# Memory-bank value product moved from fp32 operands to split fp16 operands, with the staging buffer, load order and evacuation changed to match

A Trainium2 kernel in raw Bass, reviewed for correctness before it was run.

## The reference

~~~python
import numpy as np
import jax
import jax.numpy as jnp
def _softmax(x, axis=-1):
    return jax.nn.softmax(x, axis=axis)
def _gelu(x):
    return jax.nn.gelu(x, approximate=True)
def _silu(x):
    return jax.nn.silu(x)
def _sigmoid(x):
    return jax.nn.sigmoid(x)
def _layernorm(x, axis=-1, eps=1e-05):
    m = jnp.mean(x, axis=axis, keepdims=True)
    v = jnp.var(x, axis=axis, keepdims=True)
    return (x - m) / jnp.sqrt(v + eps)
def _scatter_add(tgt, idx, src, axis=0):
    return tgt.at[idx].add(src)
def _segment_sum(src, seg, n):
    return jax.ops.segment_sum(src, seg, n)
kernel_name = 'mk_perceiver_d1_seqx_r4_1cd5a0'
def setup_inputs(seed: int=0):
    np.random.seed(seed)
    _w = jnp.asarray
    def _rec_inputs():
        import jax
        import jax.numpy as jnp
        _rk = jax.random.key(seed)
        x = -0.0002928 + 1 * jax.random.normal(jax.random.fold_in(_rk, 1), (4, 64, 256), jnp.float32)
        _lenS = 64 - jax.random.randint(jax.random.fold_in(_rk, 7), (4,), 0, max(1, 64 // 4) + 1, jnp.int32)
        _lenS2 = 1024 - jax.random.randint(jax.random.fold_in(_rk, 8), (4,), 0, max(1, 1024 // 4) + 1, jnp.int32)
        _ctx_512P = jax.random.normal(jax.random.fold_in(_rk, 11), (4, 16, 128), jnp.float32)
        _ctx_512c = jax.random.dirichlet(jax.random.fold_in(_rk, 511), 0.3 * jnp.ones((16,), jnp.float32), (4, 1024))
        _ctx_512t = jnp.einsum('bsk,bkd->bsd', _ctx_512c, _ctx_512P)
        _ctx_512t = _ctx_512t * jax.lax.rsqrt(jnp.mean(jnp.square(_ctx_512t)) + 1e-12) * 0.953939
        ctx_512 = -1.52775e-05 + 0.999936 * (_ctx_512t + 0.3 * jax.random.normal(jax.random.fold_in(_rk, 611), (4, 1024, 128), jnp.float32))
        return (x, ctx_512)
    x, ctx_512 = _rec_inputs()
    def _L0_xattn_setup():
        import jax, jax.numpy as jnp
        import numpy as np
        NUM_HEADS = 16
        HEAD_DIM = 64
        Q_DIM = 256
        KV_DIM = 128
        INNER = NUM_HEADS * HEAD_DIM
        key = jax.random.key(seed)
        ks = jax.random.split(key, 7)
        B, N, M = (32, 128, 512)
        q = jax.random.normal(ks[0], (B, N, Q_DIM), dtype=jnp.float32)
        kv = jax.random.normal(ks[1], (B, M, KV_DIM), dtype=jnp.float32)
        Wq = jax.random.normal(ks[2], (Q_DIM, INNER), dtype=jnp.float32) / np.sqrt(Q_DIM)
        Wk = jax.random.normal(ks[3], (KV_DIM, INNER), dtype=jnp.float32) / np.sqrt(KV_DIM)
        Wv = jax.random.normal(ks[4], (KV_DIM, INNER), dtype=jnp.float32) / np.sqrt(KV_DIM)
        Wo = jax.random.normal(ks[5], (INNER, Q_DIM), dtype=jnp.float32) / np.sqrt(INNER)
        bo = jax.random.normal(ks[6], (Q_DIM,), dtype=jnp.float32) * 0.01
        return {'q': q, 'kv': kv, 'Wq': Wq, 'Wk': Wk, 'Wv': Wv, 'Wo': Wo, 'bo': bo}
    _L0_xattn_all = _L0_xattn_setup()
    _L0_xattn_in = {k: v for k, v in _L0_xattn_all.items() if k in ('Wq', 'Wk', 'Wv', 'Wo', 'bo')}
    del _L0_xattn_all
    def _L0_attn_setup():
        import jax, jax.numpy as jnp
        import numpy as np
        import math
        IN_FEATURES = 256
        OUT_FEATURES = 256
        N_BANK = 2048
        N_LAYER = 12
        N_EMBD = 256
        key = jax.random.key(seed)
        kq, kk, kv = jax.random.split(key, 3)
        q = jax.random.normal(kq, (4, 512, IN_FEATURES), dtype=jnp.float32)
        k = 0.02 * jax.random.normal(kk, (N_BANK, IN_FEATURES), dtype=jnp.float32)
        v_std = 2.0 / N_LAYER / math.sqrt(N_EMBD)
        v = v_std * jax.random.normal(kv, (N_BANK, OUT_FEATURES), dtype=jnp.float32)
        return {'q': q, 'k': k, 'v': v}
    _L0_attn_all = _L0_attn_setup()
    _L0_attn_in = {k: v for k, v in _L0_attn_all.items() if k in ('k', 'v')}
    del _L0_attn_all
    def _L0_ffn_setup():
        import jax, jax.numpy as jnp
        import numpy as np
        DIM = 256
        NUM_EXPERTS = 8
        HIDDEN = 1024
        CAP_FACTOR = 2.0
        B, S = (4, 512)
        key = jax.random.key(seed)
        ks = jax.random.split(key, 6)
        scale_r = 1.0 / np.sqrt(DIM)
        scale_1 = 1.0 / np.sqrt(DIM)
        scale_2 = 1.0 / np.sqrt(HIDDEN)
        return {'x': jax.random.normal(ks[0], (B, S, DIM), dtype=jnp.float32), 'router_w': jax.random.uniform(ks[1], (NUM_EXPERTS, DIM), jnp.float32, -scale_r, scale_r), 'w1': jax.random.uniform(ks[2], (NUM_EXPERTS, DIM, HIDDEN), jnp.float32, -scale_1, scale_1), 'b1': jax.random.uniform(ks[3], (NUM_EXPERTS, HIDDEN), jnp.float32, -scale_1, scale_1), 'w2': jax.random.uniform(ks[4], (NUM_EXPERTS, HIDDEN, DIM), jnp.float32, -scale_2, scale_2), 'b2': jax.random.uniform(ks[5], (NUM_EXPERTS, DIM), jnp.float32, -scale_2, scale_2)}
    _L0_ffn_all = _L0_ffn_setup()
    _L0_ffn_in = {k: v for k, v in _L0_ffn_all.items() if k in ('router_w', 'w1', 'b1', 'w2', 'b2')}
    del _L0_ffn_all
    return {'x': x, 'ctx_512': ctx_512, 'L0_xattn_Wq': _L0_xattn_in['Wq'], 'L0_xattn_Wk': _L0_xattn_in['Wk'], 'L0_xattn_Wv': _L0_xattn_in['Wv'], 'L0_xattn_Wo': _L0_xattn_in['Wo'], 'L0_xattn_bo': _L0_xattn_in['bo'], 'L0_attn_k': _L0_attn_in['k'], 'L0_attn_v': _L0_attn_in['v'], 'L0_ffn_router_w': _L0_ffn_in['router_w'], 'L0_ffn_w1': _L0_ffn_in['w1'], 'L0_ffn_b1': _L0_ffn_in['b1'], 'L0_ffn_w2': _L0_ffn_in['w2'], 'L0_ffn_b2': _L0_ffn_in['b2']}
def reference(x, ctx_512, L0_xattn_Wq, L0_xattn_Wk, L0_xattn_Wv, L0_xattn_Wo, L0_xattn_bo, L0_attn_k, L0_attn_v, L0_ffn_router_w, L0_ffn_w1, L0_ffn_b1, L0_ffn_w2, L0_ffn_b2):
    import jax
    import jax.numpy as jnp
    def _L0_xattn_ref(q, kv, Wq, Wk, Wv, Wo, bo):
        import jax, jax.numpy as jnp
        import numpy as np
        NUM_HEADS = 16
        HEAD_DIM = 64
        Q_DIM = 256
        KV_DIM = 128
        INNER = NUM_HEADS * HEAD_DIM
        B, N, _ = q.shape
        M = kv.shape[1]
        scale = HEAD_DIM ** (-0.5)
        qh = (q @ Wq).reshape(B, N, NUM_HEADS, HEAD_DIM).transpose(0, 2, 1, 3)
        kh = (kv @ Wk).reshape(B, M, NUM_HEADS, HEAD_DIM).transpose(0, 2, 1, 3)
        vh = (kv @ Wv).reshape(B, M, NUM_HEADS, HEAD_DIM).transpose(0, 2, 1, 3)
        scores = jnp.einsum('bhnd,bhmd->bhnm', qh, kh) * scale
        attn = jax.nn.softmax(scores, axis=-1)
        out = jnp.einsum('bhnm,bhmd->bhnd', attn, vh)
        out = out.transpose(0, 2, 1, 3).reshape(B, N, INNER)
        return out @ Wo + bo
    def _L0_attn_ref(q, k, v):
        import jax, jax.numpy as jnp
        import numpy as np
        import math
        IN_FEATURES = 256
        OUT_FEATURES = 256
        N_BANK = 2048
        N_LAYER = 12
        N_EMBD = 256
        scores = jnp.einsum('btd,nd->btn', q, k)
        sqrt_n = jnp.sqrt(jnp.asarray(scores.shape[-1], scores.dtype))
        norm = jnp.linalg.norm(scores, axis=-1, keepdims=True)
        gated = jax.nn.gelu(scores / norm * sqrt_n, approximate=False)
        return jnp.einsum('btn,no->bto', gated, v)
    def _L0_ffn_ref(x, router_w, w1, b1, w2, b2):
        import jax, jax.numpy as jnp
        import numpy as np
        DIM = 256
        NUM_EXPERTS = 8
        HIDDEN = 1024
        CAP_FACTOR = 2.0
        B, S = (4, 512)
        Bz, Sz, Dz = x.shape
        E = router_w.shape[0]
        capacity = max(1, int(Sz * CAP_FACTOR / E) + 1)
        scores = jax.nn.softmax(jnp.einsum('bsd,ed->bse', x, router_w), axis=-1)
        scores_t = jnp.swapaxes(scores, 1, 2)
        gate_vals, sel_idx = jax.lax.top_k(scores_t, capacity)
        b_idx = jnp.arange(Bz)[:, None, None]
        tokens = x[b_idx, sel_idx]
        h = jnp.einsum('becd,edh->bech', tokens, w1) + b1[None, :, None, :]
        h = jax.nn.gelu(h, approximate=False)
        y = jnp.einsum('bech,ehd->becd', h, w2) + b2[None, :, None, :]
        gated = y * gate_vals[..., None]
        out = jnp.zeros_like(x).at[b_idx, sel_idx].add(gated)
        return out
    x = x + _L0_xattn_ref(_layernorm(x, axis=-1), ctx_512, L0_xattn_Wq, L0_xattn_Wk, L0_xattn_Wv, L0_xattn_Wo, L0_xattn_bo)
    x = x + _L0_attn_ref(_layernorm(x, axis=-1), L0_attn_k, L0_attn_v)
    x = x + _L0_ffn_ref(_layernorm(x, axis=-1), L0_ffn_router_w, L0_ffn_w1, L0_ffn_b1, L0_ffn_w2, L0_ffn_b2)
    return x
_drawn_inputs = setup_inputs
def setup_inputs(seed=0):
    import zlib
    import numpy as np
    out = dict(_drawn_inputs(seed))
    spreads = {}
    factors = {'L0_xattn_bo': 6.072, 'L0_ffn_b1': 8.0, 'L0_ffn_b2': 8.0}
    for name, (base, spread) in spreads.items():
        noise = np.random.default_rng([zlib.crc32(name.encode()), seed]).standard_normal(out[name].shape)
        drawn = base * np.exp(spread * noise) if base else spread * noise
        out[name] = jnp.asarray(drawn.astype(out[name].dtype))
    for name, factor in factors.items():
        out[name] = (out[name] * factor).astype(out[name].dtype)
    return out
~~~

## The kernel before

This version passed the check below.

Parts that the change does not touch are left out, as marked.

~~~python
from contextlib import ExitStack
import concourse.bass as bass
from concourse import mybir
F32 = mybir.dt.float32
I32 = mybir.dt.int32
F16 = mybir.dt.float16
ALU = mybir.AluOpType
ACT = mybir.ActivationFunctionType
AX = mybir.AxisListType
P = 128
BANK = 512
EPS = 1e-5
PSCALE = 256.0
WSCALE = 256.0
PARTS = ((0, 0), (0, 1), (1, 0))
def perceiver_kernel(nc, x, ctx_in, wq, wk, wv, wo, bo, bank_k, bank_v, router_w, w1, b1, w2, b2, out):
    B, SEQ, D = x.shape
    KEYS, CD = ctx_in.shape[1:]
    INNER = wq.shape[1]
    HD = 64
    H = INNER // HD
    NBANK = bank_k.shape[0]
    E, _, HID = w1.shape
    CAP = int(SEQ * 2.0 / E) + 1
    TOK = B * SEQ
    NJ = TOK // P
    DC = D // P
    KC = KEYS // P
    MC = INNER // P
    NB = NBANK // P
    HC = HID // P
    TPB = H * SEQ // P
    TILES = B * TPB
    GT = 4
    GROUPS = TILES // GT
    SLOTS = 2 * CAP
    AS = NJ * SLOTS
    RING = 4
    with ExitStack() as stack:
        def sb(name, shape, dt=F32):
            return stack.enter_context(nc.sbuf_tensor(name, shape, dt))
        def sem(name):
            return stack.enter_context(nc.semaphore(name))
        x_sb = sb("x_sb", [P, NJ, D])
        xn = sb("xn", [P, NJ, D])
        x1 = sb("x1", [P, NJ, D])
        xT = sb("xT", [P, DC, TOK])
        bo_bc = sb("bo_bc", [P, D])
        region_a = sb("region_a", [P, 4096])
        wk_sb = sb("wk_sb", [P, INNER])
        region_w = sb("region_w", [P, MC * CD])
        ctx_in32 = sb("ctx_in32", [P, 2, KC, CD])
        wv_sb = sb("wv_sb", [P, INNER])
        wo_sb = sb("wo_sb", [P, MC, D])
        region_q = sb("region_q", [P, 4096])
        region_c = sb("region_c", [P, 4096])
        region_x = sb("region_x", [P, 2 * KEYS])
        region_p = sb("region_p", [P, 3 * KEYS])
        region_t = sb("region_t", [P, 8192])
        region_0 = sb("region_0", [P, 4096])
        region_1 = sb("region_1", [P, 4096])
        region_k = sb("region_k", [P, 4096])
        v_sb = sb("v_sb", [P, NB, D])
        ident = sb("ident", [P, P])
        rw_sb = sb("rw_sb", [E, D])
        rwT = sb("rwT", [P, DC, E])
        b1_sb = sb("b1_sb", [E * HC, P])
        b1T = sb("b1T", [P, E * HC])
        earlier = sb("earlier", [P, SEQ])
        later = sb("later", [P, SEQ])
        slot_no = sb("slot_no", [P, NJ, AS])
        count17 = sb("count17", [P, CAP], I32)
        bn6 = sb("bn6", [P, NJ, 6])
        mv = sb("mv", [P, NJ, 2])
        vare = sb("vare", [P, NJ])
        rstd = sb("rstd", [P, NJ])
        mhalf = sb("mhalf", [P, 1])
        unread = sb("unread", [P, 1])
# ... lines 79 to 95 left out
        oT = region_a[:, :].rearrange("p (h t) -> p h t", h=H)
        x2 = x_sb
        wkT = region_w[:, :].rearrange("p (m d) -> p m d", m=MC)
        aT = region_w[:, :].rearrange("p (m t) -> p m t", m=MC)
        rb = wk_sb[:, 0:BANK]
        def halves(region, n=None):
            return region.bitcast(F16).rearrange("p (w n) -> p w n", w=2)
        qt = halves(region_q[:, :]).rearrange("p w (b h s) -> p w b h s", b=B, h=H)
        ctx_sb = halves(region_c[:, :]).rearrange("p w (b c d) -> p w b c d", b=B, c=KC)
        ctxT = halves(region_x[:, :]).rearrange("p w (n k) -> p w n k", n=2)
        w1_split = halves(region_a[:, :]).rearrange("p w (n c h) -> p w n c h", n=2, c=DC)
        probs = region_p[:, :].rearrange("p (n k) -> p n k", n=3)
        b2_bc = region_p[0:AS, 0:E * D].rearrange("p (e d) -> p e d", e=E)
        pT = halves(region_t[:, :]).rearrange("p w (n c q) -> p w n c q", n=2, c=KC)
        act_bank = region_q[:, :].rearrange("p (j n) -> p j n", j=NJ)
        actT = region_t[:, 4096:8192].rearrange("p (j i t) -> p j i t", j=NJ, i=NB)
        k_sb = region_1[:, :].rearrange("p (i d) -> p i d", i=NB)
        kT = halves(region_k[:, :]).rearrange("p w (c n) -> p w c n", c=DC)
        squares = region_x[:, :]
        xT_split = halves(wk_sb[:, BANK:BANK + DC * TOK]).rearrange("p w (c t) -> p w c t", c=DC)
        rings = [region_0, region_1, region_c, region_q]
        w1_sb = [r[:, 0:2048].rearrange("p (c n) -> p c n", c=DC) for r in rings]
        w2_sb = [r[:, 2048:4096].rearrange("p (m d) -> p m d", m=HC) for r in rings]
        at = 0
        def carve(n):
            nonlocal at
            at += n
            return region_k[:, at - n:at]
        own = carve(NJ * E * SLOTS // 2).bitcast(F16).rearrange("p (j e s) -> p j e s", j=NJ, e=E)
        xgT = halves(carve(DC * E * AS)).rearrange("p w (c e s) -> p w c e s", c=DC, e=E)
        gated = carve(2 * NJ * AS).rearrange("p (n j s) -> p n j s", n=2, j=NJ)
        gatedT = carve(2 * TOK)[0:AS, :].rearrange("p (n t) -> p n t", n=2)
        y_sb = region_t[0:AS, 0:2 * D].rearrange("p (n d) -> p n d", n=2)
        h_in = region_t[:, 1024:1024 + 2 * HC * AS].rearrange("p (n m s) -> p n m s", n=2, m=HC)
        h_act = region_t[:, 4096:4096 + 2 * HC * AS].rearrange("p (n m s) -> p n m s", n=2, m=HC)
        fin = region_t[:, 6144:6144 + NJ * D].rearrange("p (j d) -> p j d", j=NJ)
        xn_split = halves(region_t[:, 2 * D:2 * D + NJ * D]).rearrange("p w (j d) -> p w j d", j=NJ)
        h_split = halves(region_t[:, 2560:2560 + 2 * HC * AS]).rearrange("p w (n m s) -> p w n m s", n=2, m=HC)
        w2_split = [halves(r).rearrange("p w (m d) -> p w m d", m=HC)
                    for r in (ctx_in32[:, :, :, :].rearrange("p n c d -> p (n c d)"),
                              wo_sb[:, :, :].rearrange("p m d -> p (m d)"), region_x[:, :])]
        ps = stack.enter_context(nc.psum_tensor("ps", [P, 2, 4 * BANK], F32))
# ... lines 138 to 144 left out
        ctx_ld = [sem(f"ctx{b}_in") for b in range(B)]
        rw_in, b1_in, b2_in, k_in, v_in = (sem(f"{n}_in") for n in ("rw", "b1", "b2", "k", "v"))
        w1_in = [sem(f"w1_slot{n}_in") for n in range(RING)]
        w2_in = [sem(f"w2_slot{n}_in") for n in range(RING)]
# ... lines 149 to 153 left out
        rstd_ok = sem("rstd_ok")
        normed = sem("normed")
        turned = sem("turned")
        turn_act = sem("turn_act")
        turn_dve = sem("turn_dve")
        wkT_ps, wkT_ok = sem("wkT_ps"), sem("wkT_ok")
        xT_ps, xT_ok = sem("xT_ps"), sem("xT_ok")
        small_ps, small_ok = sem("small_ps"), sem("small_ok")
        ctx_hi = sem("ctx_hi")
        ctx_lo = sem("ctx_lo")
        x1T_hi = sem("x1T_hi")
        gather_dve = sem("gather_dve")
        w1_hi = sem("w1_hi")
        w1_lo = sem("w1_lo")
        w2_hi, w2_lo = sem("w2_hi"), sem("w2_lo")
        xn_hi, xn_lo = sem("xn_hi"), sem("xn_lo")
        hid_split = sem("hid_split")
        q_ps = sem("q_ps")
        qk_ps, qk_hi, qk_lo = sem("qk_ps"), sem("qk_hi"), sem("qk_lo")
        q_act = sem("q_act")
        q_dve = sem("q_dve")
        scored = sem("scored")
        maxed = sem("maxed")
        exped = sem("exped")
        recip = sem("recip")
        misc_ps = sem("misc_ps")
        misc_act = sem("misc_act")
        pv_ps = sem("pv_ps")
        attended = sem("attended")
        wo_ps = sem("wo_ps")
        x1_ok = sem("x1_ok")
# ... lines 185 to 190 left out
        gelued = sem("gelued")
        actT_ps = sem("actT_ps")
        actT_act = sem("actT_act")
        actT_dve = sem("actT_dve")
        bank_out = sem("bank_out")
        x2_ok = sem("x2_ok")
        x2T_ps = sem("x2T_ps")
        x2T_ok = sem("x2T_ok")
# ... lines 199 to 218 left out
        SETUP = 2
        extras = {TPB * b + 3: ("ctx", b + 1) for b in range(B - 1)}
        extras.update({TILES - 7 + q: ("k", q) for q in range(4)})
        STEPS = TILES + 2
# ... lines 223 to 237 left out
        MISC_ORDER = [("r", 0), ("r", 1), ("r", 2), ("r", 3), ("r", 4), ("v", 0), ("v", 1), ("r", 5), ("r", 6), ("r", 7)]
        misc_no = {key: n for n, key in enumerate(MISC_ORDER)}
        SPREAD_LAST = [E - 7, E - 4, E - 1]
# ... lines 241 to 245 left out
        def _(sp):
            def expert(e):
                n = e % RING
                if e < RING:
                    if n == 1:
                        sp.wait_ge(turned, odd("k", 3) + 1)
                    if n == 2:
                        sp.wait_ge(pv_ps, GROUPS)
                    if n == 3:
                        sp.wait_ge(actT_ps, 4 * NJ)
                else:
                    sp.wait_ge(w1_lo, 2 * (e - RING + 1))
                sp.dma_start(w1_sb[n], w1[e].rearrange("(c p) n -> p c n", p=P)).then_inc(w1_in[n], 16)
                if e >= RING:
                    sp.wait_ge(w2_lo, e - RING + 1)
                sp.dma_start(w2_sb[n], w2[e].rearrange("(m p) d -> p m d", p=P)).then_inc(w2_in[n], 16)
            sp.dma_start(x_sb[:, :, :], x.rearrange("(j b) s d -> (b s) j d", j=NJ)).then_inc(x_in, 16)
            wq_v = wq.rearrange("(c p) n -> p c n", p=P)
            sp.dma_start(wq_sb[:, :, 0:BANK], wq_v[:, :, 0:BANK]).then_inc(wq_in[0], 16)
            sp.dma_start(wk_sb[:, :], wk).then_inc(wk_in, 16)
            ctx_v = ctx_in.rearrange("b (p c) d -> b p c d", c=KC)
            sp.dma_start(ctx_in32[:, 0], ctx_v[0]).then_inc(ctx_ld[0], 16)
            sp.dma_start(rw_sb[:, :], router_w).then_inc(rw_in, 16)
            sp.dma_start(b1_sb[:, :], b1.rearrange("e (m p) -> (e m) p", p=P)).then_inc(b1_in, 16)
            sp.dma_start(wq_sb[:, :, BANK:INNER], wq_v[:, :, BANK:INNER]).then_inc(wq_in[1], 16)
            sp.dma_start(bo_bc[:, :], bo.rearrange("(a d) -> a d", a=1).to_broadcast([P, D])).then_inc(bo_in, 16)
            sp.dma_start(ctx_in32[:, 1], ctx_v[1]).then_inc(ctx_ld[1], 16)
            sp.dma_start(wv_sb[:, :], wv).then_inc(wv_in, 16)
            sp.dma_start(wo_sb[:, :, :], wo.rearrange("(m p) d -> p m d", p=P)).then_inc(wo_in, 16)
            sp.dma_start(k_sb, bank_k.rearrange("(p i) d -> p i d", i=NB)).then_inc(k_in, 16)
            sp.dma_start(v_sb[:, :, :], bank_v.rearrange("(p i) d -> p i d", i=NB)).then_inc(v_in, 16)
            expert(0)
            for b in range(2, B):
                sp.wait_ge(ctx_lo, b - 1)
                sp.wait_ge(turned, 2 if b == 2 else odd("ctx", b - 2) + 1)
                sp.dma_start(ctx_in32[:, b % 2], ctx_v[b]).then_inc(ctx_ld[b], 16)
            expert(1)
            sp.wait_ge(turned, odd("p", TILES - 1) + 1)
            sp.dma_start(b2_bc, b2.rearrange("(a e) d -> a e d", a=1).to_broadcast([AS, E, D])).then_inc(b2_in, 16)
            expert(2)
            for e in range(RING - 1, E):
                expert(e)
            out_v = out.rearrange("(j b) s d -> j (b s) d", j=NJ)
            for j in range(NJ):
                sp.wait_ge(fin_ok, j + 1)
                sp.dma_start(out_v[j], fin[:, j]).then_inc(out_done, 16)
            sp.wait_ge(out_done, 16 * NJ)
        @block.gpsimd
        def _(pool):
            steps = 0
            def link(ins):
                nonlocal steps
                steps += 1
                ins.then_inc(pool_step, 1)
                pool.wait_ge(pool_step, steps)
            def power():
                pool.tensor_tensor(rstd[:, lo:hi], vare[:, lo:hi], mhalf[:, 0:1].to_broadcast([P, hi - lo]),
                                   ALU.pow).then_inc(rstd_ok, 1)
            link(pool.memset(mhalf[:, :], -0.5))
            link(pool.memset(ident[:, :], 0.0))
            pool.affine_select(out=ident[:, :], in_=ident[:, :], compare_op=ALU.not_equal, fill=1.0,
                               base=0, pattern=[[-1, P]], channel_multiplier=1).then_inc(consts, 1)
            lo, hi = 0, NJ
            pool.wait_ge(var_ok, 1)
            power()
            def context_lo(b):
                pool.wait_ge(ctx_hi, b + 1)
                pool.tensor_tensor(ctx_sb[:, 1, b], ctx_in32[:, b % 2], ctx_sb[:, 0, b], ALU.subtract).then_inc(ctx_lo, 1)
            def second_lo(e):
                pool.wait_ge(w2_hi, e + 1)
                pool.tensor_tensor(w2_split[e % 3][:, 1], w2_sb[e % RING], w2_split[e % 3][:, 0],
                                   ALU.subtract).then_inc(w2_lo, 1)
            context_lo(0)
            pool.wait_ge(bo_in, 16)
            pool.wait_ge(x_in, 16)
            for j in range(NJ):
                pool.tensor_tensor(x1[:, j], x_sb[:, j], bo_bc[:, :], ALU.add).then_inc(resid, 1)
            for m, sign in ((earlier, 1), (later, -1)):
                link(pool.memset(m[:, :], 1.0))
                for n in range(P // SEQ):
                    rows = m[n * SEQ:(n + 1) * SEQ, :]
                    link(pool.affine_select(out=rows, in_=rows, compare_op=ALU.is_gt, fill=0.0,
                                            base=0, pattern=[[-sign, SEQ]], channel_multiplier=sign))
            link(pool.iota(count17[:, :], pattern=[[1, CAP]], base=0, channel_multiplier=0))
            link(pool.memset(slot_no[:, :, :], -1.0))
            for j in range(NJ):
                for n in range(2):
                    at_ = j * SLOTS + n * CAP
                    link(pool.tensor_copy(slot_no[64 * n:64 * n + 64, j, at_:at_ + CAP], count17[64 * n:64 * n + 64, :]))
            pool.sem_inc(consts, 1)
            for b in range(1, B):
                context_lo(b)
            n = 1
            for j, kind in ((0, "ln"), (0, "bank"), (1, "ln"), (1, "bank"), (0, "ln"), (1, "ln")):
                lo, hi = j, j + 1
                n += 1
                if kind == "ln":
                    pool.wait_ge(var_ok, n)
                    power()
                    if n == 4:
                        second_lo(0)
                        second_lo(1)
                else:
                    pool.wait_ge(var_ok, n)
                    pool.tensor_tensor(rnorm[:, lo:hi], msq[:, lo:hi], mhalf[:, 0:1], ALU.pow).then_inc(rstd_ok, 1)
            for e in range(2, E):
                second_lo(e)
        @block.tensor
        def _(pe):
# ... lines 355 to 440 left out
            def attend(k, c):
                b = k * GT // TPB
                if c == 0:
                    pe.wait_ge(turn_dve, odd("p", GT * k + GT - 1) + 1)
                    pe.wait_ge(ctx_lo, b + 1)
                    if k:
                        pe.wait_ge(attended, k)
                for cw, pw in PARTS:
                    mm = pe.matmul(bank(1, PV), ctx_sb[:, cw, b, c], pT[:, pw, k % 2, c, :],
                                   start=(c == 0 and cw + pw == 0), stop=(c == KC - 1 and cw == 1))
                if c == KC - 1:
                    mm.then_inc(pv_ps, 1)
            def values(j, half):
                if j == 0 and half == 0:
                    pe.wait_ge(wv_in, 16)
                if half == 0:
# ... lines 457 to 488 left out
            def bank_scores(j, c, parts):
# ... lines 490 to 496 left out
                for xw, kw in parts:
                    for n in range(4):
                        mm = pe.matmul(bank(j, n), xT_split[:, xw, c, j * P:(j + 1) * P],
                                       kT[:, kw, c, n * BANK:(n + 1) * BANK],
                                       start=(c == 0 and xw + kw == 0), stop=(c == DC - 1 and xw == 1))
                if c == DC - 1 and parts[-1] == PARTS[-1]:
                    mm.then_inc(bank_ps, 1)
            def turn_bank(j):
                pe.wait_ge(gelued, j + 1)
                for u in range(4):
                    for n in range(4):
                        i = 4 * u + n
                        mm = pe.transpose(bank(j, u)[:, n * P:(n + 1) * P], act_bank[:, j, i * P:(i + 1) * P], ident[:, :])
                    mm.then_inc(actT_ps, 1)
            def bank_values(j, chunks):
                pe.wait_ge(v_in, 16)
                pe.wait_ge(actT_act, 2 * j + 2)
                pe.wait_ge(actT_dve, 2 * j + 2)
                for i in chunks:
                    mm = pe.matmul(bank(j, 0)[:, 0:D], actT[:, j, i, :], v_sb[:, i, :], start=(i == 0), stop=(i == NB - 1))
                if chunks[-1] == NB - 1:
                    mm.then_inc(bank_out, 1)
            def turn_x2(j):
                pe.wait_ge(normed, 2 * NJ + j + 1)
                for c in range(DC):
                    mm = pe.transpose(bank(j, 1)[:, c * P:(c + 1) * P], xn[:, j, c * P:(c + 1) * P], ident[:, :])
                mm.then_inc(x2T_ps, 1)
            def router(j):
                pe.wait_ge(x2T_ok, j + 1)
                for c in range(DC):
                    mm = pe.matmul(bank(j, 1)[:, D:D + E], xT[:, c, j * P:(j + 1) * P], rwT[:, c, :],
                                   start=(c == 0), stop=(c == DC - 1))
                mm.then_inc(logit_ps, 1)
            def spread_prob(j):
                pe.wait_ge(prob_ok, j + 1)
# ... lines 532 to 546 left out
            def expert_up(e, slots):
# ... lines 548 to 554 left out
                for m in range(HC):
                    hid = bank(0, 2 * (e % 2) + m // 4)
                    for c in range(DC):
                        for ww, xw in PARTS:
                            mm = pe.matmul(hid[:, (m % 4) * AS + slots.start:(m % 4) * AS + slots.stop],
                                           w1_split[:, ww, e % 2, c, m * P:(m + 1) * P], xgT[:, xw, c, e, slots],
                                           start=(c == 0 and ww + xw == 0), stop=(c == DC - 1 and ww == 1))
                    if m % 4 == 3 and slots.stop == AS:
                        mm.then_inc(hid_ps, 1)
            def turn_gated(e):
# ... lines 565 to 570 left out
            def expert_down(e):
                pe.wait_ge(w2_lo, e + 1)
                pe.wait_ge(hid_split, 2 * (e + 1))
                if e:
                    pe.wait_ge(y_ok, e)
                for ww, hw in PARTS:
                    for m in range(HC):
                        mm = pe.matmul(bank(1, 1)[0:AS, 0:D], h_split[:, hw, e % 2, m, :], w2_split[e % 3][:, ww, m, :],
                                       start=(m == 0 and ww + hw == 0), stop=(m == HC - 1 and ww == 1))
                mm.then_inc(y_ps, 1)
            def mix(e):
# ... lines 582 to 674 left out
        def _(act):
            def copy_turned(u, dst, scale=None):
                act.wait_ge(turned, u + 1)
                if scale:
                    act.mul(dst, bank(1, u % 2), scale).then_inc(turn_act, 1)
                else:
                    act.copy(dst, bank(1, u % 2)).then_inc(turn_act, 1)
            def context_hi(b):
                act.wait_ge(ctx_ld[b], 16)
                act.copy(ctx_sb[:, 0, b], ctx_in32[:, b % 2]).then_inc(ctx_hi, 1)
            qk_banks = [bank(0, 2), bank(0, 3), bank(0, 0), bank(0, 1)] + [bank(1, n) for n in (TURN0, TURN1, PV, MISC)]
            def qk_hi_part(n):
# ... lines 687 to 689 left out
            act.wait_ge(xT_ps, 1)
            act.copy(xT[:, :, :], bank(0, 2)).then_inc(xT_ok, 1)
            act.wait_ge(wkT_ps, 1)
            act.copy(wkT[:, 0:4, :], bank(1, 2)).then_inc(wkT_ok, 1)
            act.wait_ge(q_ps, 1)
            act.copy(qhT[:, 0:2, :], bank(0, 0)).then_inc(q_act, 1)
            for half in range(2):
                copy_turned(half, ctxT[:, 0, 0, half * BANK:(half + 1) * BANK])
            for n in range(4):
                qk_hi_part(n)
            act.wait_ge(q_ps, 3)
            act.copy(qhT[:, 4:6, :], bank(1, PV)).then_inc(q_act, 1)
            context_hi(0)
            def misc_copy(key, dst):
# ... lines 704 to 706 left out
                else:
                    act.copy(dst, bank(1, MISC)).then_inc(misc_act, 1)
            def x1_turned(j):
                act.wait_ge(x1T_ps, j + 1)
                act.copy(xT_split[:, 0, :, j * P:(j + 1) * P], bank(1, MISC, D)).then_inc(x1T_hi, 1)
            def recip_copy(k):
                if k:
                    act.wait_ge(attended, k)
                misc_copy(("r", k), rb)
            for g in range(STEPS):
                if g >= 2:
                    q = g - 2
                    if q % GT == 0 and q // GT >= 2:
                        act.wait_ge(pv_ps, q // GT - 1)
                    for half in range(2):
# ... lines 722 to 729 left out
                if g == 1:
                    for n in range(4, 8):
                        qk_hi_part(n)
                if g >= 6 and (g - 6) % GT == 0:
                    recip_copy((g - 6) // GT)
                if g in extras:
# ... lines 736 to 740 left out
                            copy_turned(even("k", n) + half, kT[:, 0, half, n * BANK:(n + 1) * BANK])
                    if kind == "ctx":
                        context_hi(n)
                if g in (23, 24):
                    misc_copy(("v", g - 23), aT[:, 4 * (g - 23):4 * (g - 23) + 4, :])
                if g == 29:
                    x1_turned(0)
            def bank_norm(j):
                act.wait_ge(bank_ps, j + 1)
                act.activation(squares, ps[:, j, :], ACT.Square, accum_out=ssq[:, j:j + 1]).then_inc(squared, 1)
            def bank_gelu(j):
                act.wait_ge(squared, j + 1)
                act.wait_ge(rstd_ok, (3, 5)[j])
                act.activation(act_bank[:, j, :], ps[:, j, :], ACT.Gelu, scale=rnorm[:, j:j + 1]).then_inc(gelued, 1)
            def bank_turned(j):
                for u in range(2):
                    act.wait_ge(actT_ps, 4 * j + u + 1)
                    act.copy(actT[:, j, 4 * u:4 * u + 4, :], bank(j, u)).then_inc(actT_act, 1)
            def x2_turned(j):
                act.wait_ge(x2T_ps, j + 1)
                act.copy(xT[:, :, j * P:(j + 1) * P], bank(j, 1, D)).then_inc(x2T_ok, 1)
            def tokens_hi(j):
                act.wait_ge(normed, 2 * NJ + j + 1)
                act.copy(xn_split[:, 0, j, :], xn[:, j, :]).then_inc(xn_hi, 1)
            def router_exp(j):
                act.wait_ge(lmax_ok, j + 1)
                act.activation(lexp[:, j, :], bank(j, 1)[:, D:D + E], ACT.Exp, bias=lmax[:, j:j + 1],
                               accum_out=lsum[:, j:j + 1]).then_inc(lexp_ok, 1)
            def gathered(j):
                for c in range(DC):
                    act.wait_ge(gather_ps, 2 * (DC * j + c) + 1)
                    act.copy(xgT[:, 0, c, :, j * SLOTS:(j + 1) * SLOTS],
                             bank(j, 2 * c)[:, 0:E * SLOTS].rearrange("p (e s) -> p e s", e=E)).then_inc(gather_act, 1)
            def first_hi(e):
# ... lines 775 to 783 left out
            def second_hi(e):
                act.wait_ge(w2_in[e % RING], 16 * (e // RING + 1))
                if e == 0:
                    act.wait_ge(turned, odd("ctx", B - 1) + 1)
                    act.wait_ge(ctx_lo, B)
                elif e == 1:
                    act.wait_ge(wo_ps, NJ)
                elif e == 2:
                    act.wait_ge(own_ok, NJ)
                else:
                    act.wait_ge(y_ps, e - 2)
                act.copy(w2_split[e % 3][:, 0], w2_sb[e % RING]).then_inc(w2_hi, 1)
            bank_norm(0)
            recip_copy(GROUPS - 1)
            bank_gelu(0)
            bank_turned(0)
            for half in range(2):
                act.wait_ge(vp_ps, half + 1)
                act.copy(aT[:, 4 * half:4 * half + 4, :], bank(1, half)).then_inc(vp_out, 1)
            first_hi(0)
            first_hi(1)
# ... lines 805 to 819 left out
            for e in range(E):
                act.wait_ge(gatedT_ps, e + 1)
                if e >= 2:
                    act.wait_ge(mixed, e - 1)
                act.copy(gatedT[:, e % 2, :], bank(1, 0)[0:AS, 0:TOK]).then_inc(gatedT_ok, 1)
                for half in range(2):
                    act.wait_ge(hid_in, 2 * e + half + 1)
# ... lines 827 to 834 left out
        def _(dve):
            steps = 0
            def link(ins):
                nonlocal steps
                steps += 1
                ins.then_inc(dve_step, 1)
                dve.wait_ge(dve_step, steps)
            def lo_part(dst, hi, src, scale=None):
                if scale:
                    return dve.scalar_tensor_tensor(out=dst, in0=src, scalar=scale, in1=hi, op0=ALU.mult,
                                                    op1=ALU.subtract)
                return dve.tensor_tensor(dst, src, hi, ALU.subtract)
            def lo_turned(u, split, scale=None):
                dve.wait_ge(turn_act, u + 1)
                lo_part(split(1), split(0), bank(1, u % 2), scale).then_inc(turn_dve, 1)
            variances = 0
            def variance(src, js):
                nonlocal variances
                for j in js:
                    link(dve.bn_stats(bn6[:, j, :], src[:, j, :]))
                for j in js:
                    link(dve.bn_aggr(mv[:, j, :], bn6[:, j, :]))
                variances += 1
                dve.tensor_scalar(vare[:, js[0]:js[-1] + 1], mv[:, js[0]:js[-1] + 1, 1], EPS, None,
                                  ALU.add).then_inc(var_ok, 1)
                return variances
            def normalise(src, js, n):
                dve.wait_ge(rstd_ok, n)
                for j in js:
                    dve.tensor_scalar(xn[:, j, :], src[:, j, :], mv[:, j, 0:1], rstd[:, j:j + 1], ALU.subtract,
                                      ALU.mult).then_inc(normed, 1)
            dve.wait_ge(x_in, 16)
            normalise(x_sb, range(NJ), variance(x_sb, range(NJ)))
            qk_banks = [bank(0, 2), bank(0, 3), bank(0, 0), bank(0, 1)] + [bank(1, n) for n in (TURN0, TURN1, PV, MISC)]
            def qk_lo_part(n):
                dve.wait_ge(qk_hi, n + 1)
                lo_part(qt[:, 1, :, 2 * n:2 * n + 2, :].rearrange("p b q s -> p b (q s)"),
                        qt[:, 0, :, 2 * n:2 * n + 2, :].rearrange("p b q s -> p b (q s)"),
                        qk_banks[n].rearrange("p (b t) -> p b t", b=B), HD ** -0.5).then_inc(qk_lo, 1)
# ... lines 874 to 881 left out
            def scale_attended(k):
# ... lines 883 to 885 left out
                dve.tensor_tensor(oT[:, 8 * tq:8 * tq + 8, b * SEQ:(b + 1) * SEQ],
                                  bank(1, PV).rearrange("p (h s) -> p h s", s=SEQ),
                                  rb[:, :].rearrange("p (h s) -> p h s", s=SEQ), ALU.mult).then_inc(attended, 1)
            def x1_lo(j):
                dve.wait_ge(x1T_hi, j + 1)
                lo_part(xT_split[:, 1, :, j * P:(j + 1) * P], xT_split[:, 0, :, j * P:(j + 1) * P],
                        bank(1, MISC, D).rearrange("p (c t) -> p c t", c=DC)).then_inc(x1T_ok, 1)
            def first_lo(e):
                for c in range(DC):
                    dve.wait_ge(w1_hi, DC * e + c + 1)
                    lo_part(w1_split[:, 1, e % 2, c], w1_split[:, 0, e % 2, c], w1_sb[e % RING][:, c],
                            WSCALE).then_inc(w1_lo, 1)
            def gathered(j):
# ... lines 899 to 902 left out
                                                                                 e=E)).then_inc(gather_dve, 1)
            def tokens_lo(j):
                dve.wait_ge(xn_hi, j + 1)
                lo_part(xn_split[:, 1, j, :], xn_split[:, 0, j, :], xn[:, j, :]).then_inc(xn_lo, 1)
            def residual1(j):
                dve.wait_ge(wo_ps, j + 1)
                dve.wait_ge(resid, NJ)
                dve.tensor_tensor(x1[:, j, :], bank(1, MISC)[:, 0:D], x1[:, j, :], ALU.add).then_inc(x1_ok, 1)
                dve.wait_ge(x1_ok, j + 1)
            def mean_square(j):
                nonlocal variances
                dve.wait_ge(squared, j + 1)
                variances += 1
                dve.tensor_scalar(msq[:, j:j + 1], ssq[:, j:j + 1], 1.0 / NBANK, None, ALU.mult).then_inc(var_ok, 1)
            def bank_turned(j):
                for u in range(2, 4):
                    dve.wait_ge(actT_ps, 4 * j + u + 1)
                    dve.tensor_copy(actT[:, j, 4 * u:4 * u + 4, :], bank(j, u)).then_inc(actT_dve, 1)
            def residual2(j):
                dve.wait_ge(bank_out, j + 1)
                dve.tensor_tensor(x2[:, j, :], bank(j, 0)[:, 0:D], x1[:, j, :], ALU.add).then_inc(x2_ok, 1)
                dve.wait_ge(x2_ok, j + 1)
            def router_max(j):
                dve.wait_ge(logit_ps, j + 1)
                dve.tensor_reduce(lmax[:, j:j + 1], bank(j, 1)[:, D:D + E], AX.X, ALU.max, negate=True).then_inc(lmax_ok, 1)
            def router_prob(j):
                dve.wait_ge(lexp_ok, j + 1)
                link(dve.reciprocal(lrec[:, j:j + 1], lsum[:, j:j + 1]))
                dve.tensor_scalar(prob[:, j, :], lexp[:, j, :], lrec[:, j:j + 1], None, ALU.mult).then_inc(prob_ok, 1)
            def ranks(j):
                for e in range(E):
                    dve.wait_ge(spread_ps, len(SPREAD_LAST) * j + spread_place(e)[0])
                    n, at_ = spread_place(e)
                    src = bank(j, n)[:, at_ * P + SEQ:(at_ + 1) * P]
                    dve.scalar_tensor_tensor(out=compared[:, 0, e, :], in0=src, scalar=prob[:, j, e:e + 1], in1=earlier[:, :],
                                             op0=ALU.is_ge, op1=ALU.mult, accum_out=rank_ge[:, j, e:e + 1])
                    last = dve.scalar_tensor_tensor(out=compared[:, 1, e, :], in0=src, scalar=prob[:, j, e:e + 1],
                                                    in1=later[:, :], op0=ALU.is_gt, op1=ALU.mult,
                                                    accum_out=rank_gt[:, j, e:e + 1])
                link(last)
                link(dve.tensor_tensor(rank[:, j, :], rank_ge[:, j, :], rank_gt[:, j, :], ALU.add))
                dve.tensor_tensor(own[:, j], slot_no[:, j:j + 1, j * SLOTS:(j + 1) * SLOTS].to_broadcast([P, E, SLOTS]),
                                  rank[:, j, :].rearrange("p (e a) -> p e a", a=1).to_broadcast([P, E, SLOTS]),
                                  ALU.is_equal).then_inc(own_ok, 1)
            for g in range(STEPS):
                if g >= 10 and (g - 10) % GT == 0:
                    scale_attended((g - 10) // GT)
                if g < TILES:
# ... lines 951 to 964 left out
                if g >= 2:
                    q = g - 2
                    if q % GT == 0 and q // GT >= 2:
                        dve.wait_ge(pv_ps, q // GT - 1)
                    for half in range(2):
                        lo_turned(even("p", q) + half, lambda w: pT[:, w, q // GT % 2, 4 * half:4 * half + 4,
                                                                   (q % GT) * P:(q % GT + 1) * P], PSCALE)
                if g >= 5 and (g - 5) % GT == 0:
                    k = (g - 5) // GT
                    dve.wait_ge(exped, GT * k + GT)
# ... lines 975 to 982 left out
                if g == 26:
                    ln2 = variance(x1, [0])
                if g == 27:
                    normalise(x1, [0], ln2)
                if g == 29:
                    x1_lo(0)
            scale_attended(GROUPS - 2) if (STEPS - 1 - 10) // GT < GROUPS - 2 else None
            mean_square(0)
            scale_attended(GROUPS - 1)
# ... lines 992 to 1045 left out
            for e in range(E):
# ... lines 1047 to 1054 left out
                if e >= 2:
                    dve.wait_ge(mixed, e - 1)
                dve.tensor_tensor(y_sb[:, e % 2, :], bank(1, 1)[0:AS, 0:D], b2_bc[:, e, :], ALU.add).then_inc(y_ok, 1)
            dve.wait_ge(mixed, E)
            for j in range(NJ):
                dve.tensor_tensor(fin[:, j, :], bank(1, 2 + j)[:, 0:D], x2[:, j, :], ALU.add).then_inc(fin_ok, 1)
_INS = ['x', 'ctx_512', 'L0_xattn_Wq', 'L0_xattn_Wk', 'L0_xattn_Wv', 'L0_xattn_Wo', 'L0_xattn_bo', 'L0_attn_k',
        'L0_attn_v', 'L0_ffn_router_w', 'L0_ffn_w1', 'L0_ffn_b1', 'L0_ffn_w2', 'L0_ffn_b2']
_OUTS = [((4, 64, 256), 'float32')]
def kernel(**inputs):
# ... lines 1065 to 1070 left out
    for name in _INS:
        a = _np.ascontiguousarray(inputs[name])
        arrays[f"in_{name}_dram"] = a
        args.append(nc.dram_tensor(f"in_{name}_dram", a.shape, _mybir.dt.from_np(a.dtype), kind="ExternalInput").ap())
    for i, (shape, dtype) in enumerate(_OUTS):
        dt = _mybir.dt.from_np(_np.dtype(dtype))
        args.append(nc.dram_tensor(f"out_{i}_dram", shape, dt, kind="ExternalOutput").ap())
# ... lines 1078 to 1082 left out
~~~

## The change

The product of the gelu-activated bank scores with the bank values should use the three-term fp16 hi/lo scheme that some other matmuls already use. The values are loaded into `region_0` before expert 0 needs it. GpSimd scales them by 256 and splits them into `region_v` between its context tasks. The transposed activations are split during evacuation, with ScalarE writing the high half and VectorE the low half, and `residual2` removes the scale.

~~~diff
--- before.py
+++ after.py
@@ -11,8 +11,9 @@
 BANK = 512
 EPS = 1e-5
 PSCALE = 256.0
 WSCALE = 256.0
+VSCALE = 256.0
 PARTS = ((0, 0), (0, 1), (1, 0))
 def perceiver_kernel(nc, x, ctx_in, wq, wk, wv, wo, bo, bank_k, bank_v, router_w, w1, b1, w2, b2, out):
     B, SEQ, D = x.shape
     KEYS, CD = ctx_in.shape[1:]
@@ -59,9 +60,9 @@
         region_t = sb("region_t", [P, 8192])
         region_0 = sb("region_0", [P, 4096])
         region_1 = sb("region_1", [P, 4096])
         region_k = sb("region_k", [P, 4096])
-        v_sb = sb("v_sb", [P, NB, D])
+        region_v = sb("region_v", [P, NB * D])
         ident = sb("ident", [P, P])
         rw_sb = sb("rw_sb", [E, D])
         rwT = sb("rwT", [P, DC, E])
         b1_sb = sb("b1_sb", [E * HC, P])
@@ -107,9 +108,11 @@
         probs = region_p[:, :].rearrange("p (n k) -> p n k", n=3)
         b2_bc = region_p[0:AS, 0:E * D].rearrange("p (e d) -> p e d", e=E)
         pT = halves(region_t[:, :]).rearrange("p w (n c q) -> p w n c q", n=2, c=KC)
         act_bank = region_q[:, :].rearrange("p (j n) -> p j n", j=NJ)
-        actT = region_t[:, 4096:8192].rearrange("p (j i t) -> p j i t", j=NJ, i=NB)
+        actT = halves(region_t[:, 4096:8192]).rearrange("p w (j i t) -> p w j i t", j=NJ, i=NB)
+        v_sb = region_0[:, :]
+        v_split = halves(region_v[:, :])
         k_sb = region_1[:, :].rearrange("p (i d) -> p i d", i=NB)
         kT = halves(region_k[:, :]).rearrange("p w (c n) -> p w c n", c=DC)
         squares = region_x[:, :]
         xT_split = halves(wk_sb[:, BANK:BANK + DC * TOK]).rearrange("p w (c t) -> p w c t", c=DC)
@@ -165,8 +168,9 @@
         gather_dve = sem("gather_dve")
         w1_hi = sem("w1_hi")
         w1_lo = sem("w1_lo")
         w2_hi, w2_lo = sem("w2_hi"), sem("w2_lo")
+        v_lo = sem("v_lo")
         xn_hi, xn_lo = sem("xn_hi"), sem("xn_lo")
         hid_split = sem("hid_split")
         q_ps = sem("q_ps")
         qk_ps, qk_hi, qk_lo = sem("qk_ps"), sem("qk_hi"), sem("qk_lo")
@@ -272,14 +276,15 @@
             sp.dma_start(ctx_in32[:, 1], ctx_v[1]).then_inc(ctx_ld[1], 16)
             sp.dma_start(wv_sb[:, :], wv).then_inc(wv_in, 16)
             sp.dma_start(wo_sb[:, :, :], wo.rearrange("(m p) d -> p m d", p=P)).then_inc(wo_in, 16)
             sp.dma_start(k_sb, bank_k.rearrange("(p i) d -> p i d", i=NB)).then_inc(k_in, 16)
-            sp.dma_start(v_sb[:, :, :], bank_v.rearrange("(p i) d -> p i d", i=NB)).then_inc(v_in, 16)
-            expert(0)
+            sp.dma_start(v_sb.rearrange("p (i d) -> p i d", i=NB), bank_v.rearrange("(p i) d -> p i d", i=NB)).then_inc(v_in, 16)
             for b in range(2, B):
                 sp.wait_ge(ctx_lo, b - 1)
                 sp.wait_ge(turned, 2 if b == 2 else odd("ctx", b - 2) + 1)
                 sp.dma_start(ctx_in32[:, b % 2], ctx_v[b]).then_inc(ctx_ld[b], 16)
+            sp.wait_ge(v_lo, 1)
+            expert(0)
             expert(1)
             sp.wait_ge(turned, odd("p", TILES - 1) + 1)
             sp.dma_start(b2_bc, b2.rearrange("(a e) d -> a e d", a=1).to_broadcast([AS, E, D])).then_inc(b2_in, 16)
             expert(2)
@@ -334,8 +339,15 @@
                     link(pool.tensor_copy(slot_no[64 * n:64 * n + 64, j, at_:at_ + CAP], count17[64 * n:64 * n + 64, :]))
             pool.sem_inc(consts, 1)
             for b in range(1, B):
                 context_lo(b)
+                if b == 1:
+                    pool.wait_ge(v_in, 16)
+                    link(pool.tensor_scalar(v_sb, v_sb, VSCALE, None, ALU.mult))
+                elif b == 2:
+                    link(pool.tensor_copy(v_split[:, 0], v_sb))
+                elif b == 3:
+                    pool.tensor_tensor(v_split[:, 1], v_sb, v_split[:, 0], ALU.subtract).then_inc(v_lo, 1)
             n = 1
             for j, kind in ((0, "ln"), (0, "bank"), (1, "ln"), (1, "bank"), (0, "ln"), (1, "ln")):
                 lo, hi = j, j + 1
                 n += 1
@@ -508,13 +520,14 @@
                         i = 4 * u + n
                         mm = pe.transpose(bank(j, u)[:, n * P:(n + 1) * P], act_bank[:, j, i * P:(i + 1) * P], ident[:, :])
                     mm.then_inc(actT_ps, 1)
             def bank_values(j, chunks):
-                pe.wait_ge(v_in, 16)
-                pe.wait_ge(actT_act, 2 * j + 2)
-                pe.wait_ge(actT_dve, 2 * j + 2)
+                pe.wait_ge(v_lo, 1)
                 for i in chunks:
-                    mm = pe.matmul(bank(j, 0)[:, 0:D], actT[:, j, i, :], v_sb[:, i, :], start=(i == 0), stop=(i == NB - 1))
+                    pe.wait_ge(actT_dve, 4 * j + i // 4 + 1)
+                    for aw, vw in PARTS:
+                        mm = pe.matmul(bank(j, 0)[:, 0:D], actT[:, aw, j, i, :], v_split[:, vw, i * D:(i + 1) * D],
+                                       start=(i == 0 and aw + vw == 0), stop=(i == NB - 1 and aw == 1))
                 if chunks[-1] == NB - 1:
                     mm.then_inc(bank_out, 1)
             def turn_x2(j):
                 pe.wait_ge(normed, 2 * NJ + j + 1)
@@ -752,11 +765,11 @@
                 act.wait_ge(squared, j + 1)
                 act.wait_ge(rstd_ok, (3, 5)[j])
                 act.activation(act_bank[:, j, :], ps[:, j, :], ACT.Gelu, scale=rnorm[:, j:j + 1]).then_inc(gelued, 1)
             def bank_turned(j):
-                for u in range(2):
+                for u in range(4):
                     act.wait_ge(actT_ps, 4 * j + u + 1)
-                    act.copy(actT[:, j, 4 * u:4 * u + 4, :], bank(j, u)).then_inc(actT_act, 1)
+                    act.copy(actT[:, 0, j, 4 * u:4 * u + 4, :], bank(j, u)).then_inc(actT_act, 1)
             def x2_turned(j):
                 act.wait_ge(x2T_ps, j + 1)
                 act.copy(xT[:, :, j * P:(j + 1) * P], bank(j, 1, D)).then_inc(x2T_ok, 1)
             def tokens_hi(j):
@@ -914,14 +927,16 @@
                 dve.wait_ge(squared, j + 1)
                 variances += 1
                 dve.tensor_scalar(msq[:, j:j + 1], ssq[:, j:j + 1], 1.0 / NBANK, None, ALU.mult).then_inc(var_ok, 1)
             def bank_turned(j):
-                for u in range(2, 4):
-                    dve.wait_ge(actT_ps, 4 * j + u + 1)
-                    dve.tensor_copy(actT[:, j, 4 * u:4 * u + 4, :], bank(j, u)).then_inc(actT_dve, 1)
+                for u in range(4):
+                    dve.wait_ge(actT_act, 4 * j + u + 1)
+                    lo_part(actT[:, 1, j, 4 * u:4 * u + 4, :], actT[:, 0, j, 4 * u:4 * u + 4, :],
+                            bank(j, u).rearrange("p (i t) -> p i t", i=4)).then_inc(actT_dve, 1)
             def residual2(j):
                 dve.wait_ge(bank_out, j + 1)
-                dve.tensor_tensor(x2[:, j, :], bank(j, 0)[:, 0:D], x1[:, j, :], ALU.add).then_inc(x2_ok, 1)
+                dve.scalar_tensor_tensor(out=x2[:, j, :], in0=bank(j, 0)[:, 0:D], scalar=1.0 / VSCALE, in1=x1[:, j, :],
+                                         op0=ALU.mult, op1=ALU.add).then_inc(x2_ok, 1)
                 dve.wait_ge(x2_ok, j + 1)
             def router_max(j):
                 dve.wait_ge(logit_ps, j + 1)
                 dve.tensor_reduce(lmax[:, j:j + 1], bank(j, 1)[:, D:D + E], AX.X, ALU.max, negate=True).then_inc(lmax_ok, 1)
~~~

## The check

The check is the build for the chip, then a run in the instruction-level simulator with its race detector on. The run must end, and the outputs must be finite and agree with the reference within bounds. The ways it can end:

A. it passes
B. a data race: two accesses to the same memory (SBUF, PSUM or DRAM) that nothing orders, a PSUM bank conflict among them
C. a semaphore race: a wait that different increments can meet, or an increment or clear that is not ordered with a wait and can change what the wait sees
D. deadlock or hang: instructions wait on each other for ever, whether the build finds the cycle, the simulator stops, or the run times out
E. NaN or inf turns up in an output or on the way
F. wrong values: finite, but they differ from the reference by more than the check allows
G. a read of memory that was never written or still holds another tile's data, or an access out of bounds
H. the build refuses the kernel: no space, an operand or instruction that the hardware rules do not allow, or a check of the builder such as low-precision accumulation
I. the chip stops the program with an error

## The review, before the run

**Reuse of `region_0`.** In the old code `expert(0)` loaded `region_0` with no wait and passed, so nothing else uses it earlier. The new order is v DMA → `v_in` → GpSimd scale, copy, subtract → `v_lo` → `sp.wait_ge(v_lo, 1)` → `expert(0)`. The first two GpSimd operations go through `link`, so each has completed before the next issues. One `v_lo` increment therefore covers every read of `v_sb` and both halves of `v_split`. PE waits on the same increment.

**Deadlock through SP and GpSimd.** `v_lo` needs `context_lo(3)`, hence `ctx_hi` ≥ 4, hence the `ctx_ld[3]` load. SP issues that load before it waits on `v_lo`. The load needs `ctx_lo` ≥ 2, reached after `context_lo(1)` and before any v work. `v_in` needs only a DMA that SP issues with no wait. There is no cycle.

**New layout of `actT` (most dangerous alias).** The words are still 4096–8192 of `region_t`, but each tile now occupies different ones:
- hi is j=0 at 4096–5120 and j=1 at 5120–6144.
- lo is j=0 at 6144–7168 and j=1 at 7168–8192.

The low half of `pT` lies in the same words: even groups at 4096–6144, odd groups at 6144–8192. So lo of j=0 now lands on group 7, where the old j=0 tile touched only even groups.
- VectorE cannot run `bank_turned(0)` before `mean_square(0)`, because the gelu needs `rstd_ok` ≥ 3. The next call after that is `scale_attended(GROUPS - 1)`, which consumes the PV bank of `attend(7)`. PE has therefore finished reading those words.
- ScalarE writes hi after `recip_copy(GROUPS - 1)`, whose `act.wait_ge(attended, k)` with k=7 implies that `attend(6)` is done.

**Later tenants.** `h_act` is 4096–5184, so its last 64 words overlap chunk 0 of hi j=1. `hid_ps` rises only when `slots.stop == AS`. That needs the j=1 gather, which follows `bank_out` of j=1. `fin` at 6144 comes after every expert. `xn_split`, `h_in` and `h_split` lie below 4096.

**Counts.** `actT_act` and `actT_dve` each rise four times per j, eight in total. VectorE waits for `4 * j + u + 1`. PE waits for `4 * j + i // 4 + 1`, so chunks 0–3 need 1 and chunks 12–15 need 4 for j=0, and 5 to 8 for j=1. The VectorE increment also covers ScalarE's hi write. `actT_ps` is unchanged.

**PSUM.** `bank_values` overwrites `bank(j, 0)` only after the first low part, so both readers of that bank have finished. Later ScalarE and VectorE reads touch banks 1–3 while PE writes bank 0. The two readers of one bank are ordered by `actT_act`. `turn_x2` follows `bank_out`, hence all four evacuations. `start` is true only at i=0 with part (0,0), and `stop` falls on the last (1,0), so there is one accumulation group.

**Shapes and space.** `region_v` has the same bytes as the old `v_sb`, and its halves are 2 × 4096 fp16. `actT` is 2 × 16 × 128 = 4096 fp16 per half. The low-part operands are all [P, 4, 128]. Mixed fp32/fp16 subtraction already exists in `x1_lo` and `context_lo`.

**Numerics.** v has a deviation of about 0.0104, so about 2.7 after scaling, well inside fp16. Activations are a few units at most. The dropped lo·lo term is about 2^-22 relative. `1.0 / VSCALE` is exact and is applied before `x1` is added.

**Least trusted place.** VectorE's `bank_turned(j)` now depends on ScalarE's `bank_turned(j)`; before, the two were independent. For j=0 the ScalarE order is visible and safe. For j=1 the order lies in omitted lines. A hang needs `router_exp(0)` ahead of `bank_turned(1)` on ScalarE and `router_max(0)` behind it on VectorE. That would be an odd schedule for halves that used to run in parallel. An omitted wait with an old `actT_act` count is the other unseen risk.

Chances: A 0.85, B 0.04, C 0.01, D 0.04, E 0.01, F 0.02, G 0.01, H 0.02, I 0.00.

Forecast: A

## The result

The version passed the check.

## Which parts matter

Each of these was run through the same check:

- the change without its part at lines 338 to 516 (from `n = 1`) of the kernel before: was refused by the build ("IndexError: too many indices for AP: access pattern is 2-dimensional, but 3 were indexed /   line 1085, in kernel: perceiver_kernel(nc, *args) /   line 358, in perceiver_kernel: @block.tensor")
- the change without its part at lines 756 to 923 (from `for u in range(2):`) of the kernel before: was refused by the build ("IndexError: slice (Some(0), Some(4), None) for dimension 2 is out of range [0, 2] for [128, 2, 2, 16, 128] /   line 1091, in kernel: perceiver_kernel(nc, *args) /   line 687, in perceiver_kernel: @block.scalar")

## Why

The pass decides the case: with the printed lines and the omitted ones together, the race detector found nothing, the run ended, and the outputs agreed with the reference. The slips named below were not run.

**Staging buffer.** `region_0` holds the bank values before the weights of expert 0. GpSimd waits for `v_in`, scales in place under `link`, copies the high half under `link`, then subtracts with `.then_inc(v_lo, 1)`. Each linked step has completed before the next issues, so one increment covers both halves of `v_split` and the last read of `v_sb`. `sp.wait_ge(v_lo, 1)` holds back the refill by `expert(0)`. Without that wait, the weight DMA would be unordered with GpSimd.

**Place of that wait.** In SP's code the loads of contexts 2 and 3 come first and the `v_lo` wait after them. Load 3 needs `ctx_lo` ≥ 2, which GpSimd gives in `context_lo(1)`, before any v work. Had the wait stayed at the old place of `expert(0)`, before those loads, SP would wait for `v_lo`. GpSimd would stop in `context_lo(2)`, waiting for `ctx_hi` ≥ 3, which needs a load that SP had not issued.

**New addresses of `actT`.** The high halves now lie at words 4096–5120 (j=0) and 5120–6144 (j=1) of `region_t`. The low halves lie at 6144–7168 and 7168–8192.
- The low half of `pT` for group 6 is at 4096–6144. ScalarE writes there after `recip_copy(GROUPS - 1)`, whose `act.wait_ge(attended, k)` asks for 7, so groups 0 to 6 have been consumed.
- The low half of `pT` for group 7 is at 6144–8192. VectorE writes there after `scale_attended(GROUPS - 1)`: `bank_turned(0)` needs the gelu, which needs `rstd_ok` ≥ 3 and so `mean_square(0)`, and the printed code puts `scale_attended(GROUPS - 1)` directly after that.
- `h_act` covers 4096–5184 and so reaches 64 words into the j=1 tile. Its chain runs back through `slots.stop == AS` to the j=1 router and `bank_out`.

**Two readers of one PSUM bank.** VectorE waits `actT_act` ≥ `4 * j + u + 1`, so ScalarE has finished the same bank and written the high half. Keeping the old wait on `actT_ps` would have let both engines read one bank at once, and VectorE read an unwritten half. PE waits `actT_dve` ≥ `4 * j + i // 4 + 1`: 1 to 4 for j=0, 5 to 8 for j=1, against four increments per j. The first such wait also frees `bank(j, 0)` for the output.

**Accumulation.** `start` is true once, at i=0 with part (0, 0). Had it tested only `i == 0`, the second and third parts would each have restarted the sum.

**Numbers.** The values have a deviation near 0.0104, about 2.7 after the factor 256, so their low halves stay mostly in fp16's normal range. `scalar=1.0 / VSCALE` is exact and is applied before `x1` is added.

**Runs with a part left out.** Both stopped at indexing. One was refused with "access pattern is 2-dimensional, but 3 were indexed" in the tensor block, which fits the old `v_sb[:, i, :]` on the now flat `v_sb`. The other was refused with "slice (Some(0), Some(4), None) for dimension 2 is out of range [0, 2] for [128, 2, 2, 16, 128]" in the scalar block, which fits the old `actT[:, j, 4 * u:4 * u + 4, :]`. They show that layout and users had to change together. Neither reached the simulator, so they say nothing about semaphores, the scale or the split.

**Not settled.** The ScalarE and VectorE order for j=1 is in omitted lines, as is the wait at the head of `scale_attended`; only the pass covers them. No run shows whether the factor 256 or each product part was needed for the bounds.

## On a chip

The GpSimd chain that scales and splits the values should carry over: the Trainium skill's GPSIMD Engine Reference says that consecutive Pool instructions are no barrier between its cores, and the code puts a `link` wait after each of the first two steps. How the chip treats fp16 subnormals in the low halves, and how far its gelu table departs from the simulated one over this data, is answered by nothing shown.

## The review in hindsight

The forecast of A was right. The deciding step was the word-by-word map of the new `actT` over `pT`. It noticed that the low half for j=0 now lies on group 7, where the old tile lay on even groups only, and closed this with the printed order of `mean_square(0)` and `scale_attended(GROUPS - 1)`. The trace of SP and GpSimd through `ctx_lo` ≥ 2 closed another real risk.

One sentence is too narrow: "A hang needs `router_exp(0)` ahead of `bank_turned(1)` on ScalarE and `router_max(0)` behind it on VectorE." The printed helpers allow other cycles of the same kind. `tokens_hi(0)` waits for `normed` ≥ 2 * NJ + 1, the fifth increment of `normed`, which VectorE supplies in the normalise of `x2` for j=0; `x2_turned(0)` depends on the same normalise through `turn_x2(0)`. Either of them before `bank_turned(1)` on ScalarE, with that normalise after `bank_turned(1)` on VectorE, would hang as well. The order itself is in omitted lines, so it could not be settled by reading; the pass shows that none of these cycles exists.

## What to carry to other kernels

When a tile gains a hi/lo dimension inside the same bytes, work out the word range of every index again and compare it with each earlier and later tenant, because one index can move onto a different tenant's words. Change all writers and readers with the layout; here the build refused both versions that kept old users. When a second engine begins to read a PSUM bank that another engine is evacuating, make it wait on that engine's semaphore: the Trainium skill's page "PSUM — Partial Sum Buffer" reports an error and wrong data even for two reads of one bank and quadrant at once.
